# A change to a kernel

A Trainium2 kernel in raw Bass. Each change is traced through the code before it is run; then its result is given, and at the end why.

## The inputs

From the reference program:

~~~python
kernel_name = 'mk_decoder_preln_d2_seqx_r8_4beb38'
~~~

The reference program's inputs, by name, type and shape:

~~~text
x: float32 [4, 256, 256]
ctx_512: float32 [4, 1601, 64]
L0_attn_Wk: float32 [256, 256]
L0_attn_Wv: float32 [256, 256]
L0_attn_Wr: float32 [256, 256]
L0_attn_Wo: float32 [256, 256]
L0_attn_time_decay: float32 [16, 16]
L0_attn_time_first: float32 [16, 16]
L0_xattn_Wq: float32 [2048, 256]
L0_xattn_w_kc_q: float32 [16, 128, 192]
L0_xattn_w_kc_kv: float32 [16, 128, 64]
L0_xattn_W_qr: float32 [16, 192, 64]
L0_xattn_W_kr: float32 [16, 64, 64]
L0_xattn_Wo: float32 [256, 2048]
L0_ffn_gate_weight: float32 [8, 256]
L0_ffn_w1: float32 [8, 256, 256]
L0_ffn_w2: float32 [8, 256, 256]
L1_attn_w_qkv: float32 [3072, 256]
L1_attn_w_o: float32 [256, 2048]
L1_attn_qn_g: float32 [128]
L1_attn_qn_b: float32 [128]
L1_attn_kn_g: float32 [128]
L1_attn_kn_b: float32 [128]
L1_xattn_Wq: float32 [256, 256]
L1_xattn_Wkv_expand: float32 [512, 64]
L1_xattn_Wout: float32 [256, 256]
L1_ffn_router_w: float32 [16, 256]
L1_ffn_router_bias: float32 [16]
L1_ffn_Wu: float32 [16, 256, 128]
L1_ffn_Wg: float32 [16, 256, 128]
L1_ffn_Wd: float32 [16, 128, 256]
L1_ffn_Su: float32 [1, 256, 256]
L1_ffn_Sg: float32 [1, 256, 256]
L1_ffn_Sd: float32 [1, 256, 256]
~~~

## The kernel

This version passes the check below. Parts that the changes do not touch are left out, as marked.

~~~python
from contextlib import ExitStack
import numpy as np
import concourse.bass as bass
from concourse import mybir
P = 128
F32 = mybir.dt.float32
F32R = mybir.dt.float32r
BF16 = mybir.dt.bfloat16
U32 = mybir.dt.uint32
IndirectOffsetOnAxis = bass.IndirectOffsetOnAxis
ALU = mybir.AluOpType
ACT = mybir.ActivationFunctionType
AX = mybir.AxisListType.X
LN_EPS = 1e-5
B, T, C = 4, 256, 256
NT = B * T // P
KC = C // P
HALF = 512
L = 1601
LT = (L + P - 1) // P
LREST = L - (LT - 1) * P
D = 64
H = 16
PAIRS = H // 2
QW = 192
# ... lines 26 to 31 left out
TILES1 = (2 * B * T + E1 * (P - 1)) // P
# ... lines 33 to 60 left out
def decoder(nc, x, ctx_512, L0_attn_Wk, L0_attn_Wv, L0_attn_Wr, L0_attn_Wo, L0_attn_time_decay, L0_attn_time_first,
# ... lines 62 to 66 left out
    with ExitStack() as ctx:
        base = [nc.sbuf_base]
        def sb(name, shape, dt=F32):
            return ctx.enter_context(nc.sbuf_tensor(name, shape, dt))
        def sem(name):
            return ctx.enter_context(nc.semaphore(name))
        X = sb("X", [P, NT, C])
# ... lines 74 to 81 left out
        def at(name, offset, shape, dt=F32):
# ... lines 83 to 89 left out
        PS = ctx.enter_context(nc.psum_tensor("PS", [P, 8 * 512], F32))
        r_nat = at("r_nat", 112672, [P, 4, KC, C])
        r_wt = at("r_wt", 120864, [P, 4, KC, C])
        r_w = at("r_w", 0, [P, KC, B * T])
        r_wv = at("r_wv", 8192, [P, KC, B * T])
        r_sig = at("r_sig", 16384, [P, KC, B * T])
        r_num = at("r_num", 24576, [P, KC, B * T])
        r_den = at("r_den", 32768, [P, KC, B * T])
        r_decay = at("r_decay", 40960, [P, KC, B * T])
        r_ones = at("r_ones", 49152, [P, B * T])
# ... lines 100 to 102 left out
        KVR = at("KVR", 91168, [P, B, LT, D])
        U = at("U", 184576, [P, PAIRS, C])
        cosk = at("cosk", 192768, [P, LT, D])
        sink = at("sink", 196096, [P, LT, D])
        DUP = at("DUP", 192768, [P, LT, 2 * D])
        kt1 = at("kt1", 120864, [P, LT, D])
        kt2 = at("kt2", 124192, [P, LT, D])
# ... lines 110 to 116 left out
        W2E = at("W2E", 45056, [P, PAIRS, QW + 32])
# ... lines 118 to 120 left out
        W2 = at("W2", 104480, [P, PAIRS, 2, 256])
# ... lines 122 to 126 left out
        QALL = at("QALL", 0, [P, PAIRS, B, 2, T], F32R)
        z_w = [[at(f"z_w{p}{i}", 8192 * (p or PAIRS - 1) + 3072 * i, [P, KC, 3 * P], F32R) for i in range(2)] for p in range(PAIRS)]
        z_HTh, z_HTl = at("z_HTh", 176384, [P, 2, KC, HALF], F32R), at("z_HTl", 168192, [P, 2, KC, HALF], F32R)
        KH = [at("KH0", 65536, [P, L + 1], F32R), at("KH1", 78400, [P, L + 1], F32R)]
# ... lines 131 to 136 left out
        pm = [at(f"pm{i}", 143392 + 128 * i, [P, 2, 2, 4]) for i in range(2)]
        nm = [at(f"nm{i}", 143456 + 32 * i, [P, 4]) for i in range(2)]
        CTX = at("CTX", 151744, [P, PAIRS, B * T])
# ... lines 140 to 154 left out
        xs0 = nc.dram_tensor("slot_rows_3", [SLOTS0, C], F32, kind="Internal").ap()
        ys0 = nc.dram_tensor("slot_results_3", [SLOTS0, C], F32, kind="Internal").ap()
# ... lines 157 to 166 left out
        QKT = at("QKT", 0, [P, 20, B * T])
# ... lines 168 to 197 left out
        y_latT = at("y_latT", 138240, [D, B, T])
        y_hm = at("y_hm", 142336, [P, 2])
        y_kr = at("y_kr", 86016, [P, KC, B * T])
        y_km = [at("y_km0", 94208, [P, 2, B * T]), at("y_km1", 18432, [P, 2, B * T])]
        y_q = at("y_q", 143360, [P, KC, B * T])
        PAD = 32
        y_v = at("y_v", 184576, [P, B, 2, H, PAD])
        y_ax = [at("y_ax0", 176384, [P, 2, B * T]), at("y_ax1", 151552, [P, 2, B * T])]
# ... lines 206 to 240 left out
        e_hs = at("e_hs", 102400, [P, 2, B * T])
# ... lines 242 to 249 left out
        xs1 = nc.dram_tensor("token_rows_6", [B * T, C], F32, kind="Internal").ap()
        ys1 = nc.dram_tensor("tile_results_6", [TILES1 * P, C], F32, kind="Internal").ap()
# ... lines 252 to 255 left out
        banks = PsumBanks(PS, filled, emptied)
# ... lines 257 to 299 left out
        stored = sem("output_stored")
        phase_ended = sem("phase_ended")
        var_ready = sem("variances_ready")
        std_ready = sem("deviations_ready")
        hstd_ready = sem("head_deviations_ready")
        hn_ready = sem("normalised_tiles")
        dve_step = sem("dve_step")
        act_step = sem("act_step")
        pool_step = sem("pool_step")
        ones_set = sem("ones_set")
        guard_set = sem("variance_guard_set")
        w_exp = sem("rwkv_exp_ready")
        decay_exp = sem("decay_exp_ready")
        rw_ready = sem("rwkv_mixed")
        w2_cleared = sem("folded_weights_cleared")
        decay_set = sem("decays_ready")
        scan_step = sem("decayed_sums_ready")
        eps_added = sem("denominators_guarded")
        gated = sem("numerators_gated")
        q_high = sem("query_high_parts")
        dup_ready = sem("kv_duplicated")
        kt_full = sem("keys_turned")
        kh_ready = sem("key_high_parts")
        kl_ready = sem("key_low_parts")
        rows_set = sem("key_pads_set")
# ... lines 325 to 330 stand in the diff
        st_full = sem("turned_scores_filled")
        p_ready = sem("weights_exponentiated")
        ctx_part = sem("context_chunks_added")
        ctx_read = sem("context_moved_out")
        acc_step = sem("weights_added_by_pool")
        sum_full = sem("weight_sums_filled")
        norm_done = sem("context_normalised")
        mask_ready = sem("expert_choice_ready")
        e_shift = sem("logits_shifted")
        e_exp = sem("logits_exponentiated")
        comb_ready = sem("combine_ready")
        sq_ready = sem("squares_ready")
        m_part = sem("rotated_parts")
        m_sum = sem("rotated_summed")
        qk_ready = sem("rotated_ready")
        sh_ready = sem("scores_shifted")
        si_ready = sem("sums_inverted")
        sn_ready = sem("softmax_ready")
        mask_set = sem("causal_mask_ready")
        tables_ready = sem("head_rotation_tables_ready")
        m_scaled = sem("rotated_scaled")
# ... lines 352 to 390 stand in the diff
            return w[:, e, :] if len(w.shape) == 3 else w[:, e, :, :].rearrange("p k i -> p (k i)")
        A_UNITS = [(b, g, st) for b in range(B) for g in range(HKV) for st in range(2)]
        Y_UNITS = [(b, ct, hg, st) for ct in range(KC) for b in range(B) for hg in range(2) for st in range(2)]
        def heads_in_bank(tag, unit):
            return 2 if tag == "y" else 4 // (unit[-1] + 1)
        ctx.enter_context(nc.allow_non_contiguous_dma(reason="small strided loads"))
        block = ctx.enter_context(nc.Block())
        def ended(eng, n):
            eng.drain().then_inc(phase_ended, 1)
            eng.wait_ge(phase_ended, 4 * n)
        @block.tensor
        def _(pe):
            def begin(key, by):
                ps = banks.claim(key, by)
                if banks.earlier(key) is not None:
                    pe.wait_ge(*banks.emptied(banks.earlier(key)))
                return ps
            def mm(o, a, b, start=True, stop=True, **kw):
                return nc.tensor.matmul(o, a, b, start=start, stop=stop, **kw)
            def turn(key, by, parts):
                ps = begin(key, by)
                c = 0
                for a in parts:
                    r, w = a.shape
                    last = nc.tensor.transpose(ps[0:w, c:c + r], a, ident[0:r, 0:r])
# ... lines 416 to 427 left out
            def chan_product(k, key, by, w, half):
                ps = begin(key, by)
                for kc in range(KC):
                    last = mm(ps, w(kc), HT[k][:, kc, half * HALF:(half + 1) * HALF], kc == 0, kc == KC - 1)
                last.then_inc(filled, 1)
            def split_product(o, parts):
                for i, (ah, al, bh, bl) in enumerate(parts):
                    mm(o, ah, bh, i == 0, False)
                    mm(o, ah, bl, False, False)
                    last = mm(o, al, bh, False, i == len(parts) - 1)
                return last
            def out_product(key, pairs):
                ps = begin(key, "dve")
                for i, (a, b) in enumerate(pairs):
                    last = mm(ps[:, 0:C], a, b, i == 0, i == len(pairs) - 1)
# ... lines 443 to 460 left out
            for h in range(H):
                ps = begin(("w1", h), "act")
                for kc in range(KC):
                    last = mm(ps[:, kc * QW:(kc + 1) * QW], x_wq[:, h, kc * P:(kc + 1) * P], x_kcq[:, h, :])
# ... lines 465 to 473 left out
            for g in range(4):
                ps = begin(("w2t", g), "act")
                for i in range(2):
                    for s in range(2):
                        h = 4 * g + 2 * i + s
                        last = mm(ps[s * D:(s + 1) * D, i * QW:(i + 1) * QW], WkrT[:, h * D:(h + 1) * D], WqrT[:, h * QW:(h + 1) * QW])
# ... lines 480 to 482 left out
            for g in range(4):
                ps = begin(("u", g), "act")
                for i in range(2):
                    for s in range(2):
                        h = 4 * g + 2 * i + s
                        last = mm(ps[s * D:(s + 1) * D, i * C:(i + 1) * C], x_kckv[:, h, :], x_woT[:, h, :])
# ... lines 489 to 493 left out
            for p in range(PAIRS):
                ps = begin(("w2", p), "act")
                for c, (whole, rest) in enumerate(((0, P), (QW // 2, 32))):
                    o = 256 * c
                    nc.tensor.transpose(ps[:, o:o + P], W2E[:, p, whole:whole + P], ident[:, :])
                    for s in range(2):
                        rows = slice(s * D, (s + 1) * D)
                        last = mm(ps[rows, o + P + s * D:o + P + (s + 1) * D], W2E[rows, p, rest:rest + D], ident[rows, rows])
# ... lines 502 to 505 left out
                p, half = n // 2, n % 2
                pe.wait_ge(w1_split, p + 1)
                for j in range(3):
                    ps = begin(("z", p, half, j), "dve")
                    wh, wl = (w[:, :, j * P:(j + 1) * P] for w in z_w[p])
                    split_product(ps, [(wh[:, kc, :], wl[:, kc, :], z_HTh[:, half, kc, :], z_HTl[:, half, kc, :])
                                       for kc in range(KC)]).then_inc(filled, 1)
            def q_job(n):
                p, half, s = n // 2, n % 2, n % 2
                pe.wait_ge(*banks.emptied(("z", p, half, 2)))
                ps = begin(("q", p, half), "dve")
                for c, r in enumerate((zc, zs)):
                    mm(ps[0:64, :], W2[:, p, c, 0:64], r[:, s, 0, :], c == 0, False, skip_group_check=True)
                    mm(ps[64:128, :], W2[:, p, c, 64:128], r[:, s, 1, :], c == 0, False, skip_group_check=True)
                for c, r in enumerate((zc, zs)):
                    last = mm(ps, W2[:, p, c, 128:256], r[:, s, 2, :], False, c == 1, skip_group_check=True)
                last.then_inc(filled, 1)
            wait_ht(1)
            z_jobs(0)
            for n in range(2 * PAIRS):
                if n + 1 < 2 * PAIRS:
                    z_jobs(n + 1)
                q_job(n)
            ended(pe, 2)
            def st_begin(*item):
                n = ST_AT[item]
# ... lines 532 to 542 stand in the diff
                for i, lt in enumerate(range(4 * q, min(4 * q + 4, LT))):
                    w = P if lt < LT - 1 else LREST
# ... lines 545 to 567 stand in the diff
                nc.tensor.transpose(ps[0:4, 0:P], nm[u % 2][:, :], ident[:, :]).then_inc(mt_full, 1)
            def turned_scores(u, blocks):
                b, p = divmod(u, PAIRS)
                if blocks is FRONT:
                    pe.wait_ge(qh_moved[u % 2], 32 * (u // 2 + 1))
                    pe.wait_ge(qm_ready, u + 1)
                for lt in blocks:
                    w = P if lt < LT - 1 else LREST + 1
                    ps = st_begin("block", LT * u + lt)[0:w, :]
                    mm(ps, KH[b % 2][:, lt * P:lt * P + w], QALL[:, p, b, :, :], True, False)
                    mm(ps, KL[b % 2][0:68, lt * P:lt * P + w], QM[u % 2][0:68, :], False, True).then_inc(st_full, 1)
            def context(u, blocks):
                b = u // PAIRS
                if blocks is FRONT and u >= 1:
                    pe.wait_ge(ctx_read, u)
                for lt in blocks:
                    c, j = divmod(lt, 2)
                    w = P if lt < LT - 1 else LREST
                    pe.wait_ge(p_ready, LT * u + lt + 1)
                    for h in range(2):
                        last = mm(CTX_BANK[h * D:(h + 1) * D, 0:T], KVR[0:w, b, lt, :],
                                  PW[c][0:w, j * HALF + h * T:j * HALF + (h + 1) * T], lt == 0, lt == LT - 1)
                    if j == 1 or lt == LT - 1:
# ... lines 591 to 606 stand in the diff
                turned_scores(u, FRONT)
                for n in early:
                    plain_scores(n)
                if u >= 1:
# ... lines 611 to 616 stand in the diff
                if u + 1 < UNITS:
# ... lines 618 to 626 stand in the diff
            for t in range(NT):
                out_product(("xo", t), [(CTX[:, p, t * P:(t + 1) * P], U[:, p, :]) for p in range(PAIRS)])
            turn_x(2)
            ended(pe, 4)
            pe.wait_ge(moe0_loaded, 16 * 5)
            turn(("gT", 0), "act", [g_nat[:, 0:P]])
            turn(("gT", 1), "act", [g_nat[:, P:C]])
            pe.wait_ge(*banks.emptied(("gT", 1)))
            def logits0():
                ps = begin("logits0", "dve")
                for t in range(NT):
                    for kc in range(KC):
                        last = mm(ps[:, t * E0:(t + 1) * E0], HT[2][:, kc, t * P:(t + 1) * P], g_T[:, kc, :], kc == 0, kc == KC - 1)
                last.then_inc(filled, 1)
            def rank0():
                pe.wait_ge(mask_ready, NT - 1)
                ps = begin("rank0", "dve")
                mm(ps[:, 0:NT * E0], f_tri[:, :], f_oh[:, :, 0:E0], True, False)
                mm(ps[:, 0:NT * E0], ones[:, :], f_pre[:, :, 0:E0], False, True).then_inc(filled, 1)
            def slots_turned(g):
                pe.wait_ge(rows_back[g], 16)
                turn(("xg", g), "dve" if g % 2 else "act",
                     [f_xg[:, j, kc * P:(kc + 1) * P] for kc in range(KC) for j in (2 * g, 2 * g + 1)])
            def up0(e):
                pe.wait_ge(*banks.emptied(("xg", GROUP0[e])))
                if e >= 1:
                    pe.wait_ge(*banks.emptied(("xg", GROUP0[e] - 1))) if GROUP0[e] else None
                ps = begin(("u0", e), "act")
                for it in range(KC):
                    for kc in range(KC):
                        last = mm(ps[:, it * CAP0:(it + 1) * CAP0], f_w1[:, e, kc, it * P:(it + 1) * P],
                                  f_xT[:, kc, e * CAP0:(e + 1) * CAP0], kc == 0, kc == KC - 1)
                last.then_inc(filled, 1)
            def down0(e):
                pe.wait_ge(*banks.emptied(("u0", e)))
                ps = begin(("d0", e), "dve")
                for i in range(2):
                    for it in range(KC):
                        o = it * CAP0 + i * CAP0 // 2
                        last = mm(ps[0:CAP0 // 2, i * C:(i + 1) * C], f_hT[:, e % 2, o:o + CAP0 // 2], f_w2[:, e, it, :],
# ... lines 667 to 687 left out
            def qkv(n):
                t, g = n // 6, n % 6
                ps = begin(("qkv", t, g), "dve" if g < 5 else "act")
                for kc in range(KC):
                    last = mm(ps, HT[3][:, kc, t * P:(t + 1) * P], a_wT[:, kc, g * HALF:(g + 1) * HALF], kc == 0, kc == 1)
# ... lines 693 to 719 left out
            def mask(ps, st, heads):
                diagonal = ps[:, 0:heads * P * (st + 1)].rearrange("p (h k) -> p h k", h=heads)[:, :, st * P:(st + 1) * P]
                mm(diagonal, s_identb[:, :], s_maskb[:, :].unsqueeze(1).to_broadcast([P, heads, P]), True, False,
                   skip_group_check=True)
            def a_score(n, unit):
                b, g, st = unit
                tok = slice((2 * b + st) * P, (2 * b + st + 1) * P)
                nk = P * (st + 1)
                for i in range(st + 1):
                    ps = begin(("a", "s", n, i), "act")
                    heads = 4 // (st + 1)
                    mask(ps, st, heads)
                    for j in range(heads):
                        h = 4 * g + i * 2 + j
                        last = mm(ps[:, j * nk:(j + 1) * nk], QKT[:, h, tok], QKT[:, H + g, 2 * b * P:2 * b * P + nk], False,
                                  j == heads - 1, skip_group_check=True)
                    last.then_inc(filled, 1)
            def a_use(n, unit):
                b, g, st = unit
                ps = begin(("a", "o", n), "dve")
                for kb in range(st + 1):
                    last = mm(ps, a_v[:, 2 * b + kb, g * P:(g + 1) * P], s_pt[:, n % 2, kb, :], kb == 0, kb == st)
                last.then_inc(filled, 1)
            def latents():
# ... lines 744 to 748 left out
                for ct in range(KC):
                    for g in range(2):
                        pe.wait_ge(*banks.emptied(("ylat", g)))
                        ps = begin(("yk", ct, g), "act")
                        mm(ps, y_kvT[:, ct * P:(ct + 1) * P], y_latT[:, 2 * g:2 * g + 2, :]).then_inc(filled, 1)
                for b in range(B):
                    ps = begin(("yv", b), "act")
                    for kb in range(2):
                        last = mm(ps[:, kb * C:(kb + 1) * C], y_latT[:, b, kb * P:(kb + 1) * P], y_kvT[:, 2 * P:4 * P])
# ... lines 758 to 771 left out
            def y_score(n, unit):
                b, ct, hg, st = unit
                tok = slice((2 * b + st) * P, (2 * b + st + 1) * P)
                nk = P * (st + 1)
                pe.wait_ge(km_ready, 2 * (ct + 1))
                pe.wait_ge(*banks.emptied(("yq", ct, b // 2)))
                both = [begin(("y", "s", n, i), "act") for i in range(2)]
                for ps in both:
                    mask(ps, st, 2)
                for i, ps in enumerate(both):
                    rows = slice(32 * (2 * hg + i), 32 * (2 * hg + i + 1))
                    last = mm(ps[:, 0:2 * nk], y_q[rows, ct, tok], y_km[ct][rows, :, b * T:b * T + nk], False, True,
                              skip_group_check=True)
                last.then_inc(filled, 2)
            def y_use(n, unit):
                b, ct, hg, st = unit
                ps = begin(("y", "o", n), "dve")
                for kb in range(st + 1):
                    for i in range(4):
                        last = mm(ps[PAD * i:PAD * (i + 1), 0:P], y_v[:, b, kb, 8 * ct + 4 * hg + i, :],
                                  s_pt[:, n % 2, kb, i * P:(i + 1) * P], kb == 0, kb == st, skip_group_check=True)
# ... lines 793 to 808 left out
            def logits1(half):
# ... lines 810 to 812 left out
                for t in range(4 * half, 4 * half + 4):
                    for kc in range(KC):
                        last = mm(ps[:, t * E1:(t + 1) * E1], HT[5][:, kc, t * P:(t + 1) * P], m_rT[:, kc, :],
                                  kc == 0, kc == KC - 1)
                last.then_inc(filled, 1)
            def shared_up(i, n):
                half, it = divmod(n, 2)
                ps = begin((("su", "sg")[i], n), ("act", "dve_shared")[i])
                for kc in range(KC):
                    last = mm(ps, m_wug[:, E1 + it, kc, i * P:(i + 1) * P], HT[5][:, kc, half * HALF:(half + 1) * HALF],
                              kc == 0, kc == KC - 1)
                last.then_inc(filled, 1)
            def rank1():
                pe.wait_ge(choice_ready, 1)
                ps = begin("rank1", "dve")
                both = e_any[:, :, :].rearrange("p e t -> p (e t)")
                mm(ps[:, 0:P], e_trim, both)
                mm(ps[:, P:2 * P], ones[:, :], both).then_inc(filled, 1)
            def tile_tokens():
                ps = begin("ids", "dve")
                for n in range(2 * NT):
                    if n % NT == 0:
                        pe.wait_ge(onehot_ready, n // NT + 1)
                    last = mm(ps[:, 0:64], e_B[:, n, :], e_A[:, n, :, :].rearrange("p s j -> p (s j)"), n == 0, n == 2 * NT - 1)
# ... lines 837 to 840 left out
            def tile_up(j):
                pe.wait_ge(*banks.emptied(("ex", j)))
                ps = begin(("eu", j), "dve")
                for kc in range(KC):
                    last = mm(ps[:, 0:2 * P], e_xT[:, j % 2, kc, :], m_wug[:, bass.ds(of_tile[j], 1), kc, :],
# ... lines 846 to 850 left out
            def tile_down(j):
                pe.wait_ge(*banks.emptied(("eh", j)))
                ps = begin(("ey", j), "act")
                mm(ps[:, 0:C], e_hT[:, j % 2, :], m_wd[:, bass.ds(of_tile[j], 1), :]).then_inc(filled, 1)
# ... lines 855 to 886 left out
        @block.scalar
        def _(act):
            steps = [0]
            def link(ins):
                steps[0] += 1
                ins.then_inc(act_step, 1)
                act.wait_ge(act_step, steps[0])
            def copy_out(key, dst, src=None):
                ps = banks.take(key, "act")
                act.wait_ge(*banks.filled(key))
                nc.scalar.activation(dst, src(ps) if src else ps, ACT.Copy).then_inc(emptied["act"], 1)
# ... lines 898 to 953 left out
            for g in range(4):
                ps = banks.take(("w2t", g), "act")
                act.wait_ge(*banks.filled(("w2t", g)))
                src = ps[:, 0:2 * QW].rearrange("p (i q) -> p i q", i=2)
                nc.scalar.activation(W2E[:, 2 * g:2 * g + 2, 0:QW], src, ACT.Copy)
                nc.scalar.activation(W2E[:, 2 * g:2 * g + 2, QW:QW + 32], src[:, :, 0:32], ACT.Copy).then_inc(emptied["act"], 1)
            for g in range(4):
                copy_out(("u", g), U[:, 2 * g:2 * g + 2, :])
            def folded(pairs):
                for p in pairs:
                    ps = banks.take(("w2", p), "act")
                    act.wait_ge(*banks.filled(("w2", p)))
                    src = ps.rearrange("p (c w) -> p c w", c=2)
                    nc.scalar.activation(W2[:, p, :, 0:P], src[:, :, 0:P], ACT.Copy)
                    nc.scalar.activation(W2[0:D, p, :, P:P + D], src[0:D, :, P:P + D], ACT.Copy)
                    nc.scalar.activation(W2[D:P, p, :, P + D:256], src[D:P, :, P + D:256], ACT.Copy).then_inc(emptied["act"], 1)
# ... lines 970 to 973 left out
            folded(range(4, PAIRS))
# ... lines 975 to 979 left out
            for n in range(2 * PAIRS):
                p, half = n // 2, n % 2
                act.wait_ge(*banks.filled(("q", p, half)))
                for s in range(2):
                    rows = slice(s * D, (s + 1) * D)
                    src = banks.bank(("q", p, half))[rows, :].rearrange("p (b t) -> p b t", b=2)
                    nc.scalar.activation(QALL[rows, p, 2 * half:2 * half + 2, s, :], src, ACT.Copy).then_inc(q_high, 1)
            ended(act, 2)
            def keys(b, q):
                act.wait_ge(kt_full, 4 * b + q + 1)
                w = min(HALF, L - q * HALF)
                nc.scalar.activation(KH[b % 2][:, q * HALF:q * HALF + w], st_bank("keys", b, q)[:, 0:w], ACT.Copy).then_inc(kh_ready, 1)
            def weights(u, blocks):
                for lt in blocks:
                    c, j = divmod(lt, 2)
                    if u > 0 and j == 0:
                        act.wait_ge(ctx_part, CHUNKS * (u - 1) + c + 1)
                        act.wait_ge(acc_step, ADDS * (u - 1) + (max(c, 1) if c < 6 else ADDS))
                    rows = P if c < 6 else LREST
                    act.wait_ge(st_full, LT * u + lt + 1)
                    nc.scalar.activation(PW[c][0:rows, j * HALF:(j + 1) * HALF], st_bank("block", LT * u + lt)[0:rows, :],
                                         ACT.Exp).then_inc(p_ready, 1)
            def context_out(u):
                b, p = divmod(u, PAIRS)
                act.wait_ge(ctx_part, CHUNKS * (u + 1))
                nc.scalar.activation(CTX[:, p, b * T:(b + 1) * T], CTX_BANK[:, 0:T], ACT.Copy).then_inc(ctx_read, 1)
            for q in range(4):
                keys(0, q)
            for u in range(UNITS):
                weights(u, FRONT)
                if u >= 1:
                    context_out(u - 1)
                weights(u, BACK)
                if keys_due(u):
                    keys(*keys_due(u))
            context_out(UNITS - 1)
# ... lines 1016 to 1044 left out
            def scaled(n):
                act.wait_ge(hinv_ready, n + 1)
                act.wait_ge(m_sum, n + 1)
                for h in range(4):
                    m1 = a_m1[:, n % 6, h * P:(h + 1) * P]
                    ins = nc.scalar.activation(m1, m1, ACT.Copy, scale=a_ss[:, n % 4, h:h + 1])
                ins.then_inc(m_scaled, 1)
# ... lines 1052 to 1069 left out
            def softmax_units(tag, units, base_n, scale):
                for k in range(len(units) + 3):
# ... lines 1072 to 1079 left out
                    if k < len(units):
                        st = units[k][-1]
                        nk = P * (st + 1)
# ... lines 1083 to 1086 left out
                        for i in range(4 // per):
                            ps = banks.take((tag, "s", k, i), "act")
                            for j in range(per):
                                h = i * per + j
                                ins = nc.scalar.activation(s_sc[:, k % 4, h, 0:nk], ps[:, j * nk:(j + 1) * nk], ACT.Exp,
                                                           bias=s_nb[:, k % 3, h:h + 1], scale=scale,
                                                           accum_out=s_sm[:, k % 3, h:h + 1])
                                if j == per - 1:
                                    ins.then_inc(emptied["act"], 1)
# ... lines 1096 to 1147 left out
        @block.vector
        def _(dve):
            steps = [0]
            def link(ins):
                steps[0] += 1
                ins.then_inc(dve_step, 1)
                dve.wait_ge(dve_step, steps[0])
            V = nc.vector
            def copy_out(key, dst, src=None):
                ps = banks.take(key, "dve")
                dve.wait_ge(*banks.filled(key))
                V.tensor_copy(dst, src(ps) if src else ps).then_inc(emptied["dve"], 1)
            def normalise(k, g, before=None):
# ... lines 1161 to 1166 left out
                for t in tiles:
                    dve.wait_ge(dve_step, steps[0] - 3 + t - 4 * g)
                    ins = V.bn_aggr(mv[:, t, :], stats[:, t, :])
                ins.then_inc(var_ready, 1)
# ... lines 1171 to 1236 left out
                    if n >= 2:
                        dve.wait_ge(*banks.filled(("q", (n - 2) // 2, n % 2)))
                    V.tensor_tensor(zc[:, s, j, :], ps, cosq[:, j, :], ALU.mult)
                    V.tensor_tensor(zs[:, s, j, :], ps, sinq[:, j, :], ALU.mult).then_inc(emptied["dve"], 1)
            def lows(n):
                p, half, s = n // 2, n % 2, n % 2
                ps = banks.take(("q", p, half), "dve")
                dve.wait_ge(q_high, 2 * (n + 1))
                if n >= 2:
                    dve.wait_ge(q_moved[s], 32 * (n // 2))
                for i in range(2):
                    rows = slice(i * D, (i + 1) * D)
                    hi = QALL[rows, p, 2 * half:2 * half + 2, i, :].bitcast(F32)
                    ins = V.tensor_tensor(qlo[s][rows, :].rearrange("p (b t) -> p b t", b=2),
                                          ps[rows, :].rearrange("p (b t) -> p b t", b=2), hi, ALU.subtract)
                ins.then_inc(emptied["dve"], 1)
            rotate(0)
            for n in range(2 * PAIRS):
                if n + 1 < 2 * PAIRS:
                    rotate(n + 1)
                lows(n)
            ended(dve, 2)
            def keys(b, q):
                dve.wait_ge(kh_ready, 4 * b + q + 1)
                w = min(HALF, L - q * HALF)
                cols = slice(q * HALF, q * HALF + w)
# ... lines 1263 to 1285 stand in the diff
                    dve.wait_ge(st_full, LT * (u - 1))
                V.tensor_tensor(QM[u % 2][64:68, :].rearrange("p (j t) -> p j t", j=4),
                                st_bank("maxima", u)[0:4, 0:P].unsqueeze(1).to_broadcast([4, 4, P]),
                                ident[0:4, 0:4].unsqueeze(2).to_broadcast([4, 4, P]), ALU.mult).then_inc(qm_ready, 1)
# ... lines 1290 to 1317 stand in the diff
            ended(dve, 3)
            turned_norm(2, added("xo"))
            ended(dve, 4)
            def bcast(a, n):
                return a.unsqueeze(2).to_broadcast([P, a.shape[1], n])
            def first_choice(src, E, dst, m):
                link(V.tensor_reduce(f_mx[:, m, :], src, AX, ALU.max))
                link(V.tensor_tensor(f_v[:, :, 0:E], src, bcast(f_mx[:, m, :], E), ALU.is_equal))
                link(V.tensor_tensor(f_v[:, :, 0:E], f_v[:, :, 0:E], f_rev[:, :, 0:E], ALU.mult))
                link(V.tensor_reduce(f_mx[:, 3, :], f_v[:, :, 0:E], AX, ALU.max))
                link(V.tensor_tensor(dst, f_v[:, :, 0:E], bcast(f_mx[:, 3, :], E), ALU.is_equal))
            lg = f_l[:, :, 0:E0]
            dve.wait_ge(moe0_loaded, 16 * 5)
            copy_out("logits0", lg, lambda ps: ps[:, 0:NT * E0].rearrange("p (t e) -> p t e", t=NT))
            dve.wait_ge(*banks.emptied("logits0"))
            first_choice(lg, E0, f_oh[:, :, 0:E0], 0)
            V.tensor_tensor(f_b[:, :, 0:E0], lg, bcast(f_mx[:, 0, :], E0), ALU.subtract).then_inc(e_shift, 1)
            link(V.memset(f_pre[:, 0, :], 0.0))
            for t in range(1, NT):
                dve.wait_ge(mask_ready, t - 1) if t > 1 else None
                V.tensor_tensor(f_pre[:, t, 0:E0], f_pre[:, t - 1, 0:E0], f_oh[:, t - 1, 0:E0], ALU.add).then_inc(mask_ready, 1)
            dve.wait_ge(e_exp, 1)
            link(V.tensor_reduce(f_mx[:, 1, :], f_e[:, :, 0:E0], AX, ALU.add))
            link(V.reciprocal(f_mx[:, 2, :], f_mx[:, 1, :]))
            ps = banks.take("rank0", "dve")
            rank = ps[:, 0:NT * E0].rearrange("p (t e) -> p t e", t=NT)
# ... lines 1344 to 1350 left out
            link(V.tensor_reduce(f_slot[:, :], f_v[:, :, 0:E0], AX, ALU.add))
            V.tensor_copy(f_idx[:, :], f_slot[:, :]).then_inc(slots_ready, 1)
            def weigh(key, n, e):
# ... lines 1354 to 1357 left out
                for tt in range(2):
                    t = 4 * (n % 2) + 2 * key[2] + tt
                    ins = V.scalar_tensor_tensor(X[:, t, :], ps[:, tt * C:(tt + 1) * C], f_comb[:, t, e:e + 1], X[:, t, :],
                                                 ALU.mult, ALU.add)
                ins.then_inc(emptied["dve"], 1)
            def centre(kc):
                for g in range(5):
                    dve.wait_ge(*banks.emptied(("awT", kc, g)))
                for h in (0, 10):
                    qk = a_wT[:, kc, h * P:(h + 10) * P].rearrange("p (h d) -> p h d", d=P)
                    mu = a_mu[:, kc, h:h + 10]
                    link(V.tensor_reduce(mu, qk, AX, ALU.add))
# ... lines 1370 to 1398 left out
            def parts(n):
# ... lines 1400 to 1404 left out
                src, m1, m2 = ps.rearrange("p (h d) -> p h d", h=4), m1_of(n), a_m2[:, n % 2, :].rearrange("p (h d) -> p h d", h=4)
# ... lines 1406 to 1409 left out
                V.tensor_tensor(m1, src, table(a_gc[:, i, s, :]), ALU.mult)
                V.tensor_tensor(m2[:, :, 0:64], src[:, :, 64:128], table(a_gs[:, i, s, 0:64]), ALU.mult)
                V.tensor_tensor(m2[:, :, 64:128], src[:, :, 0:64], table(a_gs[:, i, s, 64:128]), ALU.mult).then_inc(m_part, 1)
                V.tensor_reduce(a_ss[:, n % 4, :], a_sq[:, n % 2, :].rearrange("p (h d) -> p h d", h=4), AX,
# ... lines 1414 to 1425 left out
            def softmax_units(tag, units, base_n, scale, after):
                for k in range(len(units) + 4):
                    if k < len(units):
                        per, nk = heads_in_bank(tag, units[k]), P * (units[k][-1] + 1)
                        for i in range(4 // per):
                            key = (tag, "s", k, i)
                            dve.wait_ge(*banks.filled(key))
                            ins = V.tensor_reduce(s_mx[:, k % 3, i * per:(i + 1) * per],
                                                  banks.bank(key)[:, 0:per * nk].rearrange("p (h k) -> p h k", h=per), AX, ALU.max)
                        link(ins)
# ... lines 1436 to 1447 left out
            def a_after(n, unit):
                b, g, st = unit
                copy_out(("a", "o", n), QKT[:, 4 * g:4 * g + 4, (2 * b + st) * P:(2 * b + st + 1) * P])
# ... lines 1451 to 1453 left out
            def y_after(n, unit):
                b, ct, hg, st = unit
                copy_out(("y", "o", n), y_ax[ct][:, hg, (2 * b + st) * P:(2 * b + st + 1) * P], lambda ps: ps[:, 0:P])
# ... lines 1457 to 1461 left out
            def hidden(n):
                half, it = divmod(n, 2)
# ... lines 1464 to 1470 left out
            for half in range(2):
                dve.wait_ge(*banks.filled(("logits1", half)))
                ins = V.tensor_tensor(half_of(f_b, half), logits[half], m_rb[:, :].unsqueeze(1).to_broadcast([P, 4, E1]), ALU.add)
            link(ins)
# ... lines 1475 to 1478 left out
            for half in range(2):
                ins = V.tensor_reduce(half_of(f_mx[:, 0, :], half), logits[half], AX, ALU.max)
            link(ins)
# ... lines 1482 to 1492 left out
            link(V.tensor_reduce(e_nt[:, :], e_cmp[:, :, :], AX, ALU.add))
# ... lines 1494 to 1499 left out
            link(V.tensor_reduce(e_slot[:, :, :], e_sel[:, :, :, :], AX, ALU.add))
# ... lines 1501 to 1513 left out
            link(V.tensor_reduce(e_ef[:, :], e_past[:, :, :], AX, ALU.add))
# ... lines 1515 to 1517 left out
            V.tensor_reduce(e_idf[:, :], ps[:, 0:64].rearrange("p (s j) -> p j s", s=2), AX, ALU.add).then_inc(emptied["dve"], 1)
# ... lines 1519 to 1543 left out
            link(V.tensor_reduce(e_s[:, :, :], e_sel[:, :, :, :], AX, ALU.add))
# ... lines 1545 to 1554 left out
        @block.gpsimd
        def _(pool):
            G = nc.gpsimd
            steps = [0]
            def link(ins):
                steps[0] += 1
                ins.then_inc(pool_step, 1)
# ... lines 1562 to 1565 left out
            G.memset(KVR[:, :, LT - 1, :], 0.0).then_inc(kv_cleared, 1)
# ... lines 1567 to 1579 left out
            def split(p):
                wide, narrow = slice(0, 2 * P), slice(2 * P, 3 * P)
                src = W1[:, :, 3 * P * p:3 * P * (p + 1)].rearrange("p k (h q) -> p k h q", h=2)
                high, low = ([w[:, :, cols].rearrange("p k (h q) -> p k h q", h=2) for cols in (wide, narrow)] for w in z_w[p])
                parts = (src[:, :, :, 0:P], src[:, :, :, P:QW])
                for i in range(2):
                    link(G.tensor_copy(high[i], parts[i]))
                for i in range(2):
                    ins = G.tensor_tensor(low[i], parts[i], high[i].bitcast(F32), ALU.subtract)
                ins.then_inc(w1_split, 1)
# ... lines 1590 to 1602 left out
            for p in range(1, PAIRS):
                if p == PAIRS - 1:
# ... lines 1605 to 1610 left out
            for k in (*KH, *KL):
# ... lines 1612 to 1615 left out
            def added_up(u):
                for i in range(5):
                    pool.wait_ge(p_ready, LT * u + 2 * i + 4)
# ... lines 1619 to 1628 left out
                pool.wait_ge(p_ready, LT * (u + 1))
                G.tensor_tensor(WS[u % 2][0:LREST, :], WS[u % 2][0:LREST, :], PW[6][0:LREST, :], ALU.add).then_inc(acc_step, 1)
            for u in range(UNITS):
                b, p = divmod(u, PAIRS)
                n = (u + 1) // PAIRS + 1 if u else 1
                if (u == 0 or p == PAIRS - 1) and n < B:
# ... lines 1635 to 1684 left out
            def over_sums(n, unit, base_n):
                nk = P * (unit[-1] + 1)
                pool.wait_ge(si_ready, base_n + n + 1)
                for h in range(4):
                    ins = G.tensor_scalar(s_sc[:, n % 4, h, 0:nk], s_sc[:, n % 4, h, 0:nk], s_ri[:, n % 4, h:h + 1], 1.0,
                                          ALU.mult, ALU.mult)
                ins.then_inc(sn_ready, 1)
# ... lines 1692 to 1697 left out
            for n, unit in enumerate(A_UNITS):
# ... lines 1699 to 1703 left out
            for n, unit in enumerate(Y_UNITS):
# ... lines 1705 to 1720 left out
        @block.sync
        def _(sp):
# ... lines 1723 to 1751 left out
            for b in range(B):
                whole = (LT - 1) * P
                sp.dma_start(KVR[:, b, 0:LT - 1, :], ctx_512[b, 0:whole, :].rearrange("(t p) d -> p t d", p=P)).then_inc(kv_loaded, 16)
                sp.dma_start(KVR[0:LREST, b, LT - 1, :], ctx_512[b, whole:L, :]).then_inc(kv_loaded, 16)
            for n in range(2 * PAIRS):
                p, half, s = n // 2, n % 2, n % 2
                sp.wait_ge(*banks.emptied(("q", p, half)))
                for i in range(2):
                    o = slice((1 - i) * D, (2 - i) * D)
                    sp.dma_start(QALL[o, p, 2 * half:2 * half + 2, i, :].bitcast(F32),
                                 qlo[s][i * D:(i + 1) * D, :].bitcast(F32).rearrange("p (b t) -> p b t", b=2)).then_inc(q_moved[s], 16)
            for s in range(2):
                sp.wait_ge(q_moved[s], 32 * PAIRS)
            sp.wait_ge(phase_ended, 4 * 2)
            for u in range(UNITS):
                b, p = divmod(u, PAIRS)
                if u >= 2:
                    sp.wait_ge(st_full, LT * (u - 1))
                for h in range(2):
                    sp.dma_start(QM[u % 2][0:D, h * T:(h + 1) * T].bitcast(F32),
                                 QALL[h * D:(h + 1) * D, p, b, h, :].bitcast(F32)).then_inc(qh_moved[u % 2], 16)
# ... lines 1773 to 1783 left out
            for i, a in enumerate((L1_attn_qn_g, L1_attn_qn_b, L1_attn_kn_g, L1_attn_kn_b)):
# ... lines 1785 to 1801 left out
            for b in range(B):
                sp.dma_start(y_lat[:, 2 * b:2 * b + 2, :], ctx_512[b, 0:T, :].rearrange("(t p) d -> p t d", p=P)).then_inc(lat_loaded, 16)
# ... lines 1804 to 1809 left out
            def up_weights(a, z):
                for i, w in enumerate((L1_ffn_Wu, L1_ffn_Wg)):
# ... lines 1812 to 1820 left out
            for i, w in enumerate((L1_ffn_Su, L1_ffn_Sg)):
# ... lines 1822 to 1835 left out
def shape_constants():
# ... lines 1837 to 1841 left out
    a = np.repeat(angles(T, QW, 10000.0), 2, axis=-1)
# ... lines 1843 to 1845 left out
    pair = lambda t: np.tile(np.concatenate([t.T[i] for i in (slice(0, P), slice(0, P), slice(P, QW), slice(P, QW))])
                             .reshape(3, P, T).transpose(1, 0, 2), (1, 1, 2))
    c["cosq_c"], c["sinq_c"] = pair(cos), pair(other)
    a = np.zeros((LT * P, D), f)
    a[:L] = np.repeat(angles(L, D, 10000.0), 2, axis=-1)
    sign = np.concatenate([-np.ones(D // 2, f), np.ones(D // 2, f)])
    rows = lambda t: t.reshape(LT, P, D).transpose(1, 0, 2)
# ... lines 1853 to 1855 left out
    row = lambda a: np.broadcast_to(np.asarray(a, f), (P, len(a)))
# ... lines 1857 to 1860 left out
    a = angles(T, P, 1000000.0)
# ... lines 1862 to 1875 left out
def kernel(**inputs):
# ... lines 1877 to 1883 left out
    for name in _INS + _CONSTS:
        a = _np.ascontiguousarray(inputs[name] if name in inputs else consts[name])
        arrays[f"in_{name}_dram"] = a
        args.append(nc.dram_tensor(f"in_{name}_dram", a.shape, _mybir.dt.from_np(a.dtype), kind="ExternalInput").ap())
    for i, (shape, dtype) in enumerate(_OUTS):
        dt = _mybir.dt.from_np(_np.dtype(dtype))
        args.append(nc.dram_tensor(f"out_{i}_dram", shape, dt, kind="ExternalOutput").ap())
# ... lines 1891 to 1894 left out
~~~

## The check

Each version is built for the chip and then run in the instruction-level simulator with its race detector on. The run must end, and the outputs must be finite and agree with the reference within bounds. A version can fail by a data race, a semaphore race, a deadlock, NaN or inf, wrong values, a read of memory that it has not written, or a refusal by the build. The simulator fills memory that was never written with NaN and refuses most reads of bytes that still belong to an earlier tile.

## Change 1, to the kernel above

~~~diff
--- before.py
+++ after.py
@@ -325,6 +325,8 @@
         qh_moved = [sem(f"query_high_rows_moved_{i}") for i in range(2)]
         nat_full = sem("plain_scores_filled")
         nat_read = sem("plain_scores_reduced")
+        tail_full = sem("plain_tails_filled")
+        tail_read = sem("plain_tails_reduced")
         mx_ready = sem("query_maxima_ready")
         mt_full = sem("query_maxima_turned")
         qm_ready = sem("maximum_rows_ready")
@@ -352,39 +354,37 @@
         hinv_ready = sem("head_deviations_inverted")
         UNITS = B * PAIRS
         CHUNKS = 7
+        PLAINS = 6
         ADDS = 7
         FRONT, BACK = range(0, 6), range(6, LT)
         CTX_BANK = PS[:, 7 * 512:8 * 512]
         def keys_due(u):
             b, p = divmod(u, PAIRS)
             return (b + 1, p // 2) if p % 2 == 0 and b < B - 1 else None
+        AHEAD = 2
         def plains_after(u):
-            return [[n for n in range(CHUNKS * (u + 1) + a, CHUNKS * (u + 1) + z) if n < CHUNKS * UNITS]
-                    for a, z in ((2, 4), (4, 6), (6, 9))]
-        ST_ITEMS = [("keys", 0, q) for q in range(4)] + [("maxima", 0)]
-        PL_ITEMS = [("plain", n) for n in range(CHUNKS + 2)]
+            return [[n for n in range(PLAINS * (u + 1) + a, PLAINS * (u + 1) + z) if n < PLAINS * UNITS]
+                    for a, z in ((2, 4), (4, 6), (6, 8))]
+        ST_ITEMS = [("keys", 0, q) for q in range(4)] + [("tail", 0), ("maxima", 0)]
         for u in range(UNITS):
-            ST_ITEMS += [("block", LT * u + lt) for lt in range(LT)]
+            ST_ITEMS += [("block", LT * u + lt) for lt in FRONT]
+            ST_ITEMS += [("tail", u + 1)] if u + 1 < UNITS else []
+            ST_ITEMS += [("block", LT * u + lt) for lt in BACK]
             ST_ITEMS += [("maxima", u + 1)] if u + 1 < UNITS else []
             ST_ITEMS += [("keys", *keys_due(u))] if keys_due(u) else []
-            PL_ITEMS += [("plain", n) for group in plains_after(u) for n in group]
-            PL_ITEMS += [("sums", u - 1)] if u else []
-        PL_ITEMS += [("sums", UNITS - 1)]
+            ST_ITEMS += [("sums", u - 1)] if u else []
+        ST_ITEMS += [("sums", UNITS - 1)]
         ST_AT = {item: n for n, item in enumerate(ST_ITEMS)}
-        PL_AT = {item: n for n, item in enumerate(PL_ITEMS)}
         def st_bank(*item):
             n = ST_AT[item] % 3
             return PS[:, n * 512:(n + 1) * 512]
-        def plain_banks(*item):
-            n = 3 + 2 * (PL_AT[item] % 2)
-            return PS[:, n * 512:(n + 2) * 512]
+        def plain_banks(n):
+            return PS[:, (3 + 2 * (n % 2)) * 512:(5 + 2 * (n % 2)) * 512]
         def st_freed(n):
             kind, *at_ = ST_ITEMS[n]
             return {"keys": lambda: (kl_ready, 4 * at_[0] + at_[1] + 1), "maxima": lambda: (qm_ready, at_[0] + 1),
-                    "block": lambda: (p_ready, at_[0] + 1)}[kind]()
-        def plain_freed(n):
-            kind, i = PL_ITEMS[n]
-            return (nat_read, i + 1) if kind == "plain" else (norm_done, i + 1)
+                    "block": lambda: (p_ready, at_[0] + 1), "tail": lambda: (tail_read, at_[0] + 1),
+                    "sums": lambda: (norm_done, at_[0] + 1)}[kind]()
         GROUP0 = [((e + 1) * CAP0 - 1) // (2 * P) for e in range(E0)]
         NEXT0 = [range(GROUP0[e] + 1 if e else 0, GROUP0[min(e + 1, E0 - 1)] + 1) for e in range(E0)]
         def expert(w, e):
@@ -532,11 +532,6 @@
                 if n >= 3:
                     pe.wait_ge(*st_freed(n - 3))
                 return st_bank(*item)
-            def plain_begin(*item):
-                n = PL_AT[item]
-                if n >= 2:
-                    pe.wait_ge(*plain_freed(n - 2))
-                return plain_banks(*item)
             def keys(b, q):
                 pe.wait_ge(dup_ready, 2 * (b + 1))
                 ps = st_begin("keys", b, q)
@@ -545,23 +540,32 @@
                     last = nc.tensor.transpose(ps[:, i * P:i * P + w], DUP[0:w, lt, :], ident[0:w, 0:w])
                 last.then_inc(kt_full, 1)
             def plain_scores(n):
-                u, i = divmod(n, CHUNKS)
+                u, i = divmod(n, PLAINS)
                 b, p = divmod(u, PAIRS)
                 if n == 0:
                     pe.wait_ge(rows_set, 1)
                     for s in range(2):
                         pe.wait_ge(q_moved[s], 32 * PAIRS)
-                both = plain_begin("plain", n)
+                if n >= 2:
+                    pe.wait_ge(nat_read, n - 1)
                 if p == 0:
-                    pe.wait_ge(kl_ready, 4 * b + (4 if i == 6 else i % 3 + 1))
+                    pe.wait_ge(kl_ready, 4 * b + i % 3 + 1)
                 for h in range(2):
-                    ps = both[:, h * 512:(h + 1) * 512]
-                    for st in range(2) if i == 6 else (i // 3,):
-                        a, z = (0, HALF) if i < 6 else (st * P, st * P + 66)
-                        k0 = 3 * HALF if i == 6 else i % 3 * HALF
-                        last = mm(ps[:, a:z], QALL[h * D:(h + 1) * D, p, b, h, st * P:(st + 1) * P],
-                                  KH[b % 2][h * D:(h + 1) * D, k0:k0 + z - a])
+                    st, k0 = i // 3, i % 3 * HALF
+                    last = mm(plain_banks(n)[:, h * 512:(h + 1) * 512], QALL[h * D:(h + 1) * D, p, b, h, st * P:(st + 1) * P],
+                              KH[b % 2][h * D:(h + 1) * D, k0:k0 + HALF])
                 last.then_inc(nat_full, 1)
+            def plain_tail(u):
+                b, p = divmod(u, PAIRS)
+                ps = st_begin("tail", u)
+                if p == 0:
+                    pe.wait_ge(kl_ready, 4 * b + 4)
+                for st in range(2):
+                    for h in range(2):
+                        a = h * 256 + st * P
+                        last = mm(ps[:, a:a + 66], QALL[h * D:(h + 1) * D, p, b, h, st * P:(st + 1) * P],
+                                  KH[b % 2][h * D:(h + 1) * D, 3 * HALF:3 * HALF + 66])
+                last.then_inc(tail_full, 1)
             def turn_maxima(u):
                 pe.wait_ge(mx_ready, u + 1)
                 ps = st_begin("maxima", u)
@@ -591,16 +595,17 @@
                         last.then_inc(ctx_part, 1)
             def weight_sums(u):
                 pe.wait_ge(acc_step, ADDS * (u + 1))
-                ps = plain_begin("sums", u)
+                ps = st_begin("sums", u)
                 for h in range(2):
                     last = mm(ps[h * D:(h + 1) * D, 0:T], ones[:, 0:D], WS[u % 2][:, h * T:(h + 1) * T])
                 last.then_inc(sum_full, 1)
             for q in range(4):
                 keys(0, q)
-            for n in range(CHUNKS):
+            for n in range(PLAINS):
                 plain_scores(n)
+            plain_tail(0)
             turn_maxima(0)
-            for n in range(CHUNKS, CHUNKS + 2):
+            for n in range(PLAINS, PLAINS + AHEAD):
                 plain_scores(n)
             for u in range(UNITS):
                 early, middle, late = plains_after(u)
@@ -611,6 +616,8 @@
                     context(u - 1, BACK)
                 for n in middle:
                     plain_scores(n)
+                if u + 1 < UNITS:
+                    plain_tail(u + 1)
                 turned_scores(u, BACK)
                 for n in late:
                     plain_scores(n)
@@ -618,9 +625,9 @@
                     turn_maxima(u + 1)
                 if keys_due(u):
                     keys(*keys_due(u))
-                context(u, FRONT)
                 if u >= 1:
                     weight_sums(u - 1)
+                context(u, FRONT)
             context(UNITS - 1, BACK)
             weight_sums(UNITS - 1)
             ended(pe, 3)
@@ -1263,23 +1270,22 @@
                 V.tensor_tensor(KL[b % 2][0:D, cols], st_bank("keys", b, q)[0:D, 0:w], KH[b % 2][0:D, cols].bitcast(F32),
                                 ALU.subtract).then_inc(kl_ready, 1)
             def maxima(n):
-                u, i = divmod(n, CHUNKS)
+                u, i = divmod(n, PLAINS)
                 dve.wait_ge(nat_full, n + 1)
                 if i == 0 and u >= 2:
                     dve.wait_ge(mx_ready, u - 1)
-                src = plain_banks("plain", n).rearrange("p (h c) -> p h c", h=2)
-                if i < 6:
-                    ins = V.tensor_reduce(pm[u % 2][:, :, i // 3, i % 3], src, AX, ALU.max)
-                else:
-                    src = src[:, :, 0:2 * P].rearrange("p h (s c) -> p h s c", s=2)[:, :, :, 0:LREST]
-                    ins = V.tensor_reduce(pm[u % 2][:, :, :, 3], src, AX, ALU.max)
-                ins.then_inc(nat_read, 1)
-                if i == 6:
-                    dve.wait_ge(nat_read, n + 1)
-                    if u >= 2:
-                        dve.wait_ge(mt_full, u - 1)
-                    V.tensor_reduce(nm[u % 2][:, :].rearrange("p (h s) -> p h s", h=2), pm[u % 2][:, :, :, :], AX, ALU.max,
-                                    negate=True).then_inc(mx_ready, 1)
+                src = plain_banks(n).rearrange("p (h c) -> p h c", h=2)
+                V.tensor_reduce(pm[u % 2][:, :, i // 3, i % 3], src, AX, ALU.max).then_inc(nat_read, 1)
+            def tail_maxima(u):
+                dve.wait_ge(tail_full, u + 1)
+                src = st_bank("tail", u).rearrange("p (h s c) -> p h s c", h=2, s=2)[:, :, :, 0:LREST]
+                V.tensor_reduce(pm[u % 2][:, :, :, 3], src, AX, ALU.max).then_inc(tail_read, 1)
+                dve.wait_ge(nat_read, PLAINS * (u + 1))
+                dve.wait_ge(tail_read, u + 1)
+                if u >= 2:
+                    dve.wait_ge(mt_full, u - 1)
+                V.tensor_reduce(nm[u % 2][:, :].rearrange("p (h s) -> p h s", h=2), pm[u % 2][:, :, :, :], AX, ALU.max,
+                                negate=True).then_inc(mx_ready, 1)
             def maximum_rows(u):
                 dve.wait_ge(mt_full, u + 1)
                 if u >= 2:
@@ -1290,28 +1296,31 @@
             def normalised(u):
                 b, p = divmod(u, PAIRS)
                 dve.wait_ge(sum_full, u + 1)
-                sums = plain_banks("sums", u)[:, 0:T]
+                sums = st_bank("sums", u)[:, 0:T]
                 link(V.reciprocal(sums, sums))
                 dve.wait_ge(ctx_read, u + 1)
                 out_ = CTX[:, p, b * T:(b + 1) * T]
                 V.tensor_tensor(out_, out_, sums, ALU.mult).then_inc(norm_done, 1)
             for q in range(4):
                 keys(0, q)
-            for n in range(CHUNKS):
+            for n in range(PLAINS):
                 maxima(n)
+            tail_maxima(0)
             maximum_rows(0)
-            for n in range(CHUNKS, CHUNKS + 2):
+            for n in range(PLAINS, PLAINS + AHEAD):
                 maxima(n)
             for u in range(UNITS):
                 early, middle, late = plains_after(u)
-                for n in (*early, *middle, *late[0:2]):
+                for n in (*early, *middle):
+                    maxima(n)
+                if u + 1 < UNITS:
+                    tail_maxima(u + 1)
+                for n in late:
                     maxima(n)
                 if u + 1 < UNITS:
                     maximum_rows(u + 1)
                 if keys_due(u):
                     keys(*keys_due(u))
-                for n in late[2:]:
-                    maxima(n)
                 if u >= 1:
                     normalised(u - 1)
             normalised(UNITS - 1)
~~~

### Trace

1. The diff in order.
 - New semaphores `tail_full`, `tail_read`.
 - `PLAINS = 6`, `AHEAD = 2`; `plains_after` now uses offsets 2-4, 4-6, 6-8. `ST_ITEMS` gains "tail" and "sums", and `PL_ITEMS` goes. `plain_banks(n)` gives banks 3,4 or 5,6 by parity; `st_freed` gains two kinds.
 - PE: `plain_begin` removed; `plain_scores` waits on `nat_read` directly. New `plain_tail(u)` writes one bank of ring 0-2; `weight_sums` uses that ring and moves before `context(u, FRONT)`.
 - DVE: `maxima` loses its seventh case. New `tail_maxima` writes `pm[...,3]` and `nm`. `normalised` reads the ring bank, and the loop order changes.

2. Does the PE claim ring items in list order? The list starts keys 0-3, tail 0, maxima 0. It then runs, per u, blocks 0-5, tail u+1, blocks 6-12, maxima u+1, keys due, sums u-1. PE issues `keys` four times, `plain_tail(0)`, `turn_maxima(0)`. Each trip then runs FRONT, `plain_tail(u + 1)`, BACK, `turn_maxima(u + 1)`, `keys`, `weight_sums(u - 1)`. Trip 0 has no sums on either side. The last trip has no tail or maxima, and sums UNITS-1 follows it. The orders agree.

3. Do the plain banks keep a guard without `plain_begin`? `if n >= 2: pe.wait_ge(nat_read, n - 1)` means `maxima(n-2)` has finished, and n-2 has the same parity. For n=2 the wait is 1, which is `maxima(0)`, banks 3,4. Sums no longer use these banks, so no other reader exists.

4. Are all six maxima present before the unit's reduction? Plains 0-7 come before the loop. Trip 0 gives early 8,9, middle 10,11, late 12,13. `tail_maxima(1)` waits `nat_read` 12, satisfied by n 0-11, all issued earlier on DVE. A middle trip u=10 has early 68,69 and middle 70,71, and `tail_maxima(11)` waits 72, which agrees. The last trip's lists are empty: n starts at 194, above 191. The pm column 3 write is followed by `dve.wait_ge(tail_read, u + 1)` before the reduction reads it. Reuse of pm by unit u+2 is held by `mx_ready` at i == 0, and nm reuse by `mt_full`.

5. Can moving sums into the ring deadlock? Take trip u with keys due: block 12, maxima u+1, keys, sums u-1, then next blocks 0,1,2. Next block 2 waits `norm_done` u. DVE reaches `normalised(u-1)` after the tail, late maxima, rows and keys of trip u. It needs `sum_full` u, issued by PE in trip u, and `ctx_read` u, from `context_out(u-1)` after `weights(u, FRONT)`. That in turn needs `ctx_part` 7u, from `context(u-1, BACK)` in trip u. None depends on trip u+1. Sums itself waits `acc_step` 7u, whose printed needs are `p_ready` up to 13u; some pool lines are left out. No cycle appears in the printed lines. Block 8 of trip u waits `tail_read` u+2, and DVE gets there after middle maxima already issued by PE before the tail, so that closes too. The final sums has block 11 three places back.

6. Are the tail operands valid? Columns are 0, 128, 256, 384, each 66 wide, ending at 450, inside one 512-column bank. The view `(h s c)` with c=128 reads 65 of each 66, and LREST = 1601 - 1536 = 65. KH has 1602 columns, and 1536+66 = 1602 fits. The pad column is covered by the `rows_set` wait taken at n == 0, earlier on PE. At p == 0 the wait `kl_ready` 4b+4 is met by `keys(b,3)`, due at p=6 of the previous batch, one trip before the tail. Each matmul starts its own group and none accumulates later, so clearing has_written bits costs nothing.

7. Which array rows do the tail matmuls use, and into which bank? Operands are `QALL[h * D:(h + 1) * D, ...]` and `KH[b % 2][h * D:(h + 1) * D, ...]`. So h=0 contracts over partitions 0-63 and h=1 over 64-127: two row tiles of 64 rows. Each writes all 128 output partitions. Before, h selected the bank: `both[:, h * 512:(h + 1) * 512]`. Now `a = h * 256 + st * P`, all in `ps = st_begin("tail", u)`, one bank. For tail 0, ring index 4, that is bank 1: h=0 writes columns 0-65, h=1 columns 256-321, then h=0 128-193, h=1 384-449, back to back.

8. Does anything keep the two row tiles apart? The Trainium skill's TensorE page says matmuls of different row groups run concurrently, starting about 4 ns apart. Its PSUM page says different row tiles may not access one PSUM bank at the same time, that software must order them, and that such writes into one bank × quadrant raise PSUM_COLLISION. Disjoint columns do not help. Between the four matmuls there is no wait; only the last increments `tail_full`. Completion in program order does not stop their streams overlapping.

9. Does other printed code put row tiles in one bank? `y_score` gives each row tile its own bank through `both`. The `w2` jobs use row tiles 0-63 and 64-127 in one bank, but write output partitions `rows`, different quadrants. `weight_sums` and `context` contract from partition 0 in both halves. `plain_scores` keeps h in separate banks. The tail alone has two row tiles of one height share both bank and quadrants with nothing between them.

10. Weighing. Ring order, bank release, pm/nm handling and progress all close. The open place is `plain_tail`: matmuls from two row tiles writing one bank and the same quadrants, unordered, first at `plain_tail(0)` and in every unit after. The expectation is a reported PSUM bank conflict; the remaining doubt is whether the check models concurrency within TensorE.

Verdict before the run: it fails with a data race (chance of passing: 27 in 100).

### Result

The version failed with a data race.

~~~text
PsumBankConflict: PSUM bank conflict (core 0): PE WRITE(PS) and the earlier PE WRITE(PS) both use PSUM bank 1, partitions 0-31, and nothing orders them: the earlier instruction is PE instruction #674 and engine PE is only synchronized with PE instructions through #669. PSUM collision: two Tensor Engine matmuls from different row tiles (stationary operands at SBUF partitions 0 and 64, tiling mode 64x128) write the same PSUM bank quadrant (partitions 0-127 and 0-127) without ordering. The PE array runs different row tiles of one tiling mode concurrently; on trn2 this is NRT error 1004 (PSUM_COLLISION) at 4 or more fp32 columns per matmul and silently wrong sums at 1-2 columns.
Prior Instruction I-1155 :  PE Matmult wait:S[key_low_parts]>=4 out=[dt.float32@PS_set+512:[[4096, 128], [1, 66]]] in=[dt.float32r@KH0_110_set+1536:[[1602, 64], [1, 66]], dt.float32r@QALL_91_set:[[16384, 64], [1, 128]]] start_tensor_calc=True stop_tensor_calc=True tile_size=(64, 128) tile_position=(0, 0) 
Current Instruction I-1156 :  PE Matmult out=[dt.float32@PS_set+768:[[4096, 128], [1, 66]]] in=[dt.float32r@KH0_110_set+104064:[[1602, 64], [1, 66]], dt.float32r@QALL_91_set+1048832:[[16384, 64], [1, 128]]] start_tensor_calc=True stop_tensor_calc=True tile_size=(64, 128) tile_position=(64, 0) 
~~~

## Trying a fix

Steps 7 and 8 found it: I-1155 (rows from partition 0, PS+512) and I-1156 (rows from 64, PS+768) are `plain_tail(0)`'s h=0 and h=1 in bank 1. A repair must remove the row tiles or separate them. Contracting all 128 rows, as `turned_scores` does, needs neither a second bank nor a wait.

~~~diff
--- before.py
+++ after.py
@@ -564,6 +564,6 @@
                     for h in range(2):
                         a = h * 256 + st * P
-                        last = mm(ps[:, a:a + 66], QALL[h * D:(h + 1) * D, p, b, h, st * P:(st + 1) * P],
-                                  KH[b % 2][h * D:(h + 1) * D, 3 * HALF:3 * HALF + 66])
+                        last = mm(ps[:, a:a + 66], QALL[:, p, b, h, st * P:(st + 1) * P],
+                                  KH[b % 2][:, 3 * HALF:3 * HALF + 66])
                 last.then_inc(tail_full, 1)
             def turn_maxima(u):
~~~

All four tail matmuls now use one full-height row tile, so they stay in order. The other half of `QALL` holds the query low parts, covered by the `q_moved` waits at n == 0, and `KH` carries the key in both halves, as `turned_scores` needs. The tail scores gain a tiny term, and the maximum is only a shift that normalisation cancels. The remaining risk is a second fault in the ring or in left-out pool lines, since the run stopped at the first tail. Chance of passing: 88 in 100.

The patched version passed the check.

The pass confirms that with every tail matmul contracting all 128 partitions no unordered row tiles of one tiling mode are left that write the same bank and quadrants, and that the ring order, the waits and the left-out pool lines show no second fault in the check; the patched version was not run on a chip. It cures the fault and adds no wait. It gives up the overlap of two half-height row tiles. Giving h=1 a ring bank of its own would be another place to mend.

## Why change 1 failed

The deciding rule stands in the Trainium skill's PSUM page: different row tiles may not access one PSUM bank at the same time, and software must order them. Before the change `both[:, h * 512:(h + 1) * 512]` gave each row tile of the tail scores its own bank, so no order was needed.

A chip would be harmed: at 66 fp32 columns per matmul this is error 1004. Not run on one.

The trace in hindsight. The trace's forecast was right. Steps 7 and 8 decided it, and they hold. The recount agrees: the last column end is 384 + 66 = 450; `tail_maxima(11)` waits 72, met by n 0-71; the last trip's list would start at 6 * 32 + 2 = 194. The failing run settles the doubt in step 10: the check does model concurrency inside the PE. Step 5 rests partly on left-out pool lines, as it says. The failing run stopped before testing its claim of progress; the patched version, with the same ring order and waits, ran to the end and bears it out.

To carry over. When matmuls from different row tiles (here partitions 0-63 and 64-127) write one PSUM bank, check whether they write the same quadrants unordered. Disjoint columns do not separate two row tiles.
